# First-layer attention: re-laid aliased SBUF buffers, a new logit-tile schedule for the first head pair, and moved feature-split, reciprocal-store and logit-load work

A Trainium2 kernel in raw Bass, reviewed for correctness before it was run.

## The reference

~~~python
import numpy as np
import jax
import jax.numpy as jnp
def _softmax(x, axis=-1):
    return jax.nn.softmax(x, axis=axis)
def _gelu(x):
    return jax.nn.gelu(x, approximate=True)
def _silu(x):
    return jax.nn.silu(x)
def _sigmoid(x):
    return jax.nn.sigmoid(x)
def _layernorm(x, axis=-1, eps=1e-05):
    m = jnp.mean(x, axis=axis, keepdims=True)
    v = jnp.var(x, axis=axis, keepdims=True)
    return (x - m) / jnp.sqrt(v + eps)
def _scatter_add(tgt, idx, src, axis=0):
    return tgt.at[idx].add(src)
def _segment_sum(src, seg, n):
    return jax.ops.segment_sum(src, seg, n)
kernel_name = 'mk_gnn_ffn_d1_gnn_r8_9b7e7c'
def setup_inputs(seed: int=0):
    np.random.seed(seed)
    _w = jnp.asarray
    def _rec_inputs():
        import jax
        import jax.numpy as jnp
        _gk = jax.random.key(seed)
        x = -0.0001126 + 1 * jax.random.normal(jax.random.fold_in(_gk, 1), (1250, 768), jnp.float32)
        _s = jax.random.randint(jax.random.fold_in(_gk, 2), (10000,), 0, 1250, jnp.int32)
        _d = jax.random.randint(jax.random.fold_in(_gk, 3), (10000,), 0, 1250, jnp.int32)
        _loop = jnp.arange(1250, dtype=jnp.int32)
        src = jnp.concatenate([_s, _d, _loop])
        dst = jnp.concatenate([_d, _s, _loop])
        _o = jnp.argsort(dst, stable=True)
        src = src[_o]
        dst = dst[_o]
        return (x, src, dst)
    x, src, dst = _rec_inputs()
    def _L0_gnn_setup():
        import jax, jax.numpy as jnp
        import numpy as np
        N_NODES = 1250
        NEG_SLOPE = 0.2
        EPS = 1e-16
        def gat_layer(x, W, att_src, att_dst, bias, src, dst, heads, out_ch, concat):
            n = x.shape[0]
            h = (x @ W.T).reshape(n, heads, out_ch)
            a_src = jnp.einsum('nhc,hc->nh', h, att_src)
            a_dst = jnp.einsum('nhc,hc->nh', h, att_dst)
            e = a_src[src] + a_dst[dst]
            e = jax.nn.leaky_relu(e, NEG_SLOPE)
            m = jax.ops.segment_max(e, dst, num_segments=n)
            ex = jnp.exp(e - m[dst])
            denom = jax.ops.segment_sum(ex, dst, num_segments=n)
            alpha = ex / (denom[dst] + EPS)
            msg = alpha[:, :, None] * h[src]
            out = jax.ops.segment_sum(msg, dst, num_segments=n)
            if concat:
                out = out.reshape(n, heads * out_ch)
            else:
                out = out.mean(axis=1)
            return out + bias
        key = jax.random.key(seed)
        ks = jax.random.split(key, 12)
        x = jax.random.normal(ks[0], (N_NODES, 768), dtype=jnp.float32)
        edge_index = jax.random.randint(ks[1], (2, 20000), 0, N_NODES, dtype=jnp.int64)
        s1 = 1.0 / np.sqrt(768.0)
        W1 = jax.random.normal(ks[2], (8 * 128, 768), dtype=jnp.float32) * s1
        att_src1 = jax.random.normal(ks[3], (8, 128), dtype=jnp.float32) * (1.0 / np.sqrt(128.0))
        att_dst1 = jax.random.normal(ks[4], (8, 128), dtype=jnp.float32) * (1.0 / np.sqrt(128.0))
        b1 = jnp.zeros((8 * 128,), dtype=jnp.float32)
        s2 = 1.0 / np.sqrt(1024.0)
        W2 = jax.random.normal(ks[5], (1 * 768, 1024), dtype=jnp.float32) * s2
        att_src2 = jax.random.normal(ks[6], (1, 768), dtype=jnp.float32) * (1.0 / np.sqrt(768.0))
        att_dst2 = jax.random.normal(ks[7], (1, 768), dtype=jnp.float32) * (1.0 / np.sqrt(768.0))
        b2 = jnp.zeros((768,), dtype=jnp.float32)
        return {'x': x, 'edge_index': edge_index, 'W1': W1, 'att_src1': att_src1, 'att_dst1': att_dst1, 'b1': b1, 'W2': W2, 'att_src2': att_src2, 'att_dst2': att_dst2, 'b2': b2}
    _L0_gnn_all = _L0_gnn_setup()
    _L0_gnn_in = {k: v for k, v in _L0_gnn_all.items() if k in ('W1', 'att_src1', 'att_dst1', 'b1', 'W2', 'att_src2', 'att_dst2', 'b2')}
    del _L0_gnn_all
    def _L0_ffn_setup():
        import jax, jax.numpy as jnp
        import numpy as np
        ATOM = {'vm': 0, 'im': 1, 'cm': 2, 'sc': 3, 'cc': 4}
        TASK_PAIRS = [('vm', 'sc'), ('vm', 'cc'), ('im', 'sc'), ('im', 'cc'), ('cm', 'sc'), ('cm', 'cc')]
        SRC_IDX = np.array([[ATOM[l], ATOM[r]] for l, r in TASK_PAIRS], dtype=np.int32)
        DST_IDX = np.array([[ATOM[r], ATOM[l]] for l, r in TASK_PAIRS], dtype=np.int32)
        NCLS = 6
        NATOMS = 5
        def _l2norm(x, eps=1e-12):
            return x / jnp.clip(jnp.linalg.norm(x, axis=-1, keepdims=True), eps)
        key = jax.random.key(seed)
        ks = jax.random.split(key, 12)
        B, NPATCH, D, H = (64, 197, 768, 384)
        std = 0.02
        x = jax.random.normal(ks[0], (B, NCLS + NPATCH, D), dtype=jnp.float32)
        fc1_w = jax.random.normal(ks[1], (H, D), dtype=jnp.float32) * std
        fc1_b = jnp.zeros((H,), jnp.float32)
        fc2_w = jax.random.normal(ks[2], (D, H), dtype=jnp.float32) * std
        fc2_b = jnp.zeros((D,), jnp.float32)
        gate_pair = jax.random.normal(ks[3], (NCLS, 2, D), dtype=jnp.float32) * std
        atom_in_w = jax.random.normal(ks[4], (NATOMS, H, D), dtype=jnp.float32) * std
        atom_in_b = jax.random.normal(ks[5], (NATOMS, H), dtype=jnp.float32) * std
        atom_out_w = jax.random.normal(ks[6], (NATOMS, D, H), dtype=jnp.float32) * std
        atom_out_b = jax.random.normal(ks[7], (NATOMS, D), dtype=jnp.float32) * std
        balance_bias = jnp.zeros((NCLS, 2), jnp.float32)
        return {'x': x, 'fc1_w': fc1_w, 'fc1_b': fc1_b, 'fc2_w': fc2_w, 'fc2_b': fc2_b, 'gate_pair': gate_pair, 'atom_in_w': atom_in_w, 'atom_in_b': atom_in_b, 'atom_out_w': atom_out_w, 'atom_out_b': atom_out_b, 'balance_bias': balance_bias}
    _L0_ffn_all = _L0_ffn_setup()
    _L0_ffn_in = {k: v for k, v in _L0_ffn_all.items() if k in ('fc1_w', 'fc1_b', 'fc2_w', 'fc2_b', 'gate_pair', 'atom_in_w', 'atom_in_b', 'atom_out_w', 'atom_out_b', 'balance_bias')}
    del _L0_ffn_all
    return {'x': x, 'src': src, 'dst': dst, 'L0_gnn_W1': _L0_gnn_in['W1'], 'L0_gnn_att_src1': _L0_gnn_in['att_src1'], 'L0_gnn_att_dst1': _L0_gnn_in['att_dst1'], 'L0_gnn_b1': _L0_gnn_in['b1'], 'L0_gnn_W2': _L0_gnn_in['W2'], 'L0_gnn_att_src2': _L0_gnn_in['att_src2'], 'L0_gnn_att_dst2': _L0_gnn_in['att_dst2'], 'L0_gnn_b2': _L0_gnn_in['b2'], 'L0_ffn_fc1_w': _L0_ffn_in['fc1_w'], 'L0_ffn_fc1_b': _L0_ffn_in['fc1_b'], 'L0_ffn_fc2_w': _L0_ffn_in['fc2_w'], 'L0_ffn_fc2_b': _L0_ffn_in['fc2_b'], 'L0_ffn_gate_pair': _L0_ffn_in['gate_pair'], 'L0_ffn_atom_in_w': _L0_ffn_in['atom_in_w'], 'L0_ffn_atom_in_b': _L0_ffn_in['atom_in_b'], 'L0_ffn_atom_out_w': _L0_ffn_in['atom_out_w'], 'L0_ffn_atom_out_b': _L0_ffn_in['atom_out_b'], 'L0_ffn_balance_bias': _L0_ffn_in['balance_bias']}
def reference(x, src, dst, L0_gnn_W1, L0_gnn_att_src1, L0_gnn_att_dst1, L0_gnn_b1, L0_gnn_W2, L0_gnn_att_src2, L0_gnn_att_dst2, L0_gnn_b2, L0_ffn_fc1_w, L0_ffn_fc1_b, L0_ffn_fc2_w, L0_ffn_fc2_b, L0_ffn_gate_pair, L0_ffn_atom_in_w, L0_ffn_atom_in_b, L0_ffn_atom_out_w, L0_ffn_atom_out_b, L0_ffn_balance_bias):
    import jax
    import jax.numpy as jnp
    def _L0_gnn_ref(x, edge_index, W1, att_src1, att_dst1, b1, W2, att_src2, att_dst2, b2):
        import jax, jax.numpy as jnp
        import numpy as np
        N_NODES = 1250
        NEG_SLOPE = 0.2
        EPS = 1e-16
        def gat_layer(x, W, att_src, att_dst, bias, src, dst, heads, out_ch, concat):
            n = x.shape[0]
            h = (x @ W.T).reshape(n, heads, out_ch)
            a_src = jnp.einsum('nhc,hc->nh', h, att_src)
            a_dst = jnp.einsum('nhc,hc->nh', h, att_dst)
            e = a_src[src] + a_dst[dst]
            e = jax.nn.leaky_relu(e, NEG_SLOPE)
            m = jax.ops.segment_max(e, dst, num_segments=n)
            ex = jnp.exp(e - m[dst])
            denom = jax.ops.segment_sum(ex, dst, num_segments=n)
            alpha = ex / (denom[dst] + EPS)
            msg = alpha[:, :, None] * h[src]
            out = jax.ops.segment_sum(msg, dst, num_segments=n)
            if concat:
                out = out.reshape(n, heads * out_ch)
            else:
                out = out.mean(axis=1)
            return out + bias
        src, dst = (edge_index[0], edge_index[1])
        h = gat_layer(x, W1, att_src1, att_dst1, b1, src, dst, heads=8, out_ch=128, concat=True)
        h = jax.nn.relu(h)
        out = gat_layer(h, W2, att_src2, att_dst2, b2, src, dst, heads=1, out_ch=768, concat=True)
        return out
    def _L0_ffn_ref(x, fc1_w, fc1_b, fc2_w, fc2_b, gate_pair, atom_in_w, atom_in_b, atom_out_w, atom_out_b, balance_bias):
        import jax, jax.numpy as jnp
        import numpy as np
        ATOM = {'vm': 0, 'im': 1, 'cm': 2, 'sc': 3, 'cc': 4}
        TASK_PAIRS = [('vm', 'sc'), ('vm', 'cc'), ('im', 'sc'), ('im', 'cc'), ('cm', 'sc'), ('cm', 'cc')]
        SRC_IDX = np.array([[ATOM[l], ATOM[r]] for l, r in TASK_PAIRS], dtype=np.int32)
        DST_IDX = np.array([[ATOM[r], ATOM[l]] for l, r in TASK_PAIRS], dtype=np.int32)
        NCLS = 6
        NATOMS = 5
        def _l2norm(x, eps=1e-12):
            return x / jnp.clip(jnp.linalg.norm(x, axis=-1, keepdims=True), eps)
        src = jnp.asarray(SRC_IDX)
        dst = jnp.asarray(DST_IDX)
        D = x.shape[-1]
        H = atom_in_w.shape[1]
        cls_tokens = x[:, :NCLS]
        patch_tokens = x[:, NCLS:]
        patch_out = jax.nn.gelu(patch_tokens @ fc1_w.T + fc1_b, approximate=False) @ fc2_w.T + fc2_b
        gate_in = _l2norm(cls_tokens.astype(jnp.float32))
        gate_w = _l2norm(gate_pair.astype(jnp.float32))
        gate_logits = jnp.einsum('bnd,nrd->bnr', gate_in, gate_w) + balance_bias[None]
        route_probs = jax.nn.softmax(gate_logits, axis=-1)
        chosen_route = jnp.argmax(route_probs, axis=-1)
        hid_all = jax.nn.gelu(jnp.einsum('bnd,ahd->bnah', cls_tokens, atom_in_w) + atom_in_b[None, None], approximate=False)
        sh_pair = hid_all[:, jnp.arange(NCLS)[:, None], src, :]
        route_out_w = atom_out_w[dst.reshape(-1)].reshape(NCLS, 2, D, H)
        route_candidates = jnp.einsum('bnrh,nrdh->bnrd', sh_pair, route_out_w) + atom_out_b[dst][None]
        chosen_w = jnp.take_along_axis(route_probs, chosen_route[..., None], axis=-1)
        chosen_cand = jnp.take_along_axis(route_candidates, chosen_route[:, :, None, None], axis=2)[:, :, 0]
        cls_out = chosen_cand * chosen_w.astype(chosen_cand.dtype)
        return jnp.concatenate([cls_out, patch_out], axis=1)
    edge_index = jnp.stack([src, dst])
    x = x + _L0_gnn_ref(_layernorm(x, axis=-1), edge_index, L0_gnn_W1, L0_gnn_att_src1, L0_gnn_att_dst1, L0_gnn_b1, L0_gnn_W2, L0_gnn_att_src2, L0_gnn_att_dst2, L0_gnn_b2)
    x = x + _L0_ffn_ref(_layernorm(x, axis=-1)[None], L0_ffn_fc1_w, L0_ffn_fc1_b, L0_ffn_fc2_w, L0_ffn_fc2_b, L0_ffn_gate_pair, L0_ffn_atom_in_w, L0_ffn_atom_in_b, L0_ffn_atom_out_w, L0_ffn_atom_out_b, L0_ffn_balance_bias)[0]
    return x
_drawn_inputs = setup_inputs
def setup_inputs(seed=0):
    import zlib
    import numpy as np
    out = dict(_drawn_inputs(seed))
    spreads = {'L0_gnn_b1': (0.0, 0.1),
     'L0_gnn_b2': (0.0, 0.1),
     'L0_ffn_fc1_b': (0.0, 0.334),
     'L0_ffn_fc2_b': (0.0, 0.1),
     'L0_ffn_balance_bias': (0.0, 0.8)}
    factors = {'L0_gnn_att_dst1': 5.077,
     'L0_gnn_att_src2': 7.814,
     'L0_gnn_att_dst2': 64.0,
     'L0_ffn_gate_pair': 64.0,
     'L0_ffn_atom_in_w': 8.0,
     'L0_ffn_atom_in_b': 30.805,
     'L0_ffn_atom_out_w': 8.0,
     'L0_ffn_atom_out_b': 64.0}
    for name, (base, spread) in spreads.items():
        noise = np.random.default_rng([zlib.crc32(name.encode()), seed]).standard_normal(out[name].shape)
        drawn = base * np.exp(spread * noise) if base else spread * noise
        out[name] = jnp.asarray(drawn.astype(out[name].dtype))
    for name, factor in factors.items():
        out[name] = (out[name] * factor).astype(out[name].dtype)
    return out
~~~

## The kernel before

This version passed the check below.

Parts that the change does not touch are left out, as marked.

~~~python
from contextlib import ExitStack
import concourse.bass as bass
from concourse import mybir
F32 = mybir.dt.float32
F32R = mybir.dt.float32r
F16 = mybir.dt.float16
I32 = mybir.dt.int32
ACT = mybir.ActivationFunctionType
ALU = mybir.AluOpType
RMAX = bass.bass_isa.ReduceOp.max
N, D = 1250, 768
H, C = 8, 128
HC = H * C
FH = 384
NE = 21250
NP = 125
NT = N // NP
NG = NT // 2
GW = 2 * NP
CE = 125
NCH = NE // CE
NS = NCH // 2
SUB = 5
NW = NT * SUB
WD = N // NW
TRIP = 3
VISIT = 2 * TRIP - 1
NTRIP = (NCH + VISIT - 1) // VISIT
COLS = 2 * NCH + 4
CLOSE = 16
KD, KC, KF = D // 128, HC // 128, FH // 128
HALF = D // 2
NCLS, NATOM = 6, 5
TOK = 32
QW = D // 4
UNIT0, PIECE = 256, 128
UNITS = [range(0, 8), range(8, NATOM * KF)]
SLOPE = 0.2
EPS = 1e-16
LN_EPS = 1e-5
NORM_EPS = 1e-12
FLOOR = -1e29
LATE = 6
BATCHES = 3 * H // 2
TURNED_BANKS = NG * NG * H
PIECES = [0, 834, 1667, 2500]
RING = 5
PART = 0
FIRST = 8 * NP
FUSED = NT - 2
CENTRED = range(0, FUSED)
ROWT = FUSED - 1
ROWN = ROWT * NP
WH = HC + 2 * H
THIRDS = ((6, 0, 352), (7, 352, 704), (5, 704, WH))
HALVES = ((6, 0, 512), (7, 512, HC))
LAST_HALVES = ((4, 0, 512), (7, 512, HC))
LOGIT0 = HC - 704
TURNED = 256
CUT = 112
ROWS = ((0, CUT), (CUT, NP))
TWO = 16 * len(ROWS)
TBANK = [0, 1, 6, 7, 5]
FIRST_TBANK = [0, 1, 2, 3, 5]
SECOND_TBANK = [6, 0, 1, 5, 3]
T5BANK = [[0, 1, 4, 5, 6]] + [[0, 1, 3, 0, 1]] * (NG - 1)
YBANK = [0, 1, 6]
LAST_YBANK = [(1, 3), (4, 5)]
LAST_UP = [(2, 2, 2), (1, 0, 6)]
COLUMN0 = 256
ATOM_SRC = [(0, 3), (0, 4), (1, 3), (1, 4), (2, 3), (2, 4)]
def ds(start, size):
    return bass.ds(start, size)
def alone(engine):
    engine.nop(nofuse=True)
def freed(engine, semaphore, value):
    if not (isinstance(value, int) and value <= 0):
        engine.wait_ge(semaphore, value)
def at(hh, k, lag):
    kk = k - lag
    return (kk // NG) % 2, kk % NG, 2 * NG * hh + kk, 2 * hh + kk // NG
def batch(hh, k, first):
    if k == NG:
        return 3 * hh, 2 * hh, 0, 0, NT
    if k == NG + LATE // 2:
        return 3 * hh + 1, 2 * hh + 1, 1, 0, LATE
    if k == 0 and not first:
        return 3 * hh + -1, 2 * hh + -1, 1, LATE, NT
    if k == 2 * NG:
        return 3 * hh + 2, 2 * hh + 1, 1, LATE, NT
    return None
def blocks(k, first):
    if first and k < 3:
        return [(2 * k, 2 * k + 1)]
    if first and k == 3:
        return [(6,), (7, 8)]
    if k == 0:
        return [(0,), (1, 2)]
    if k == 2 * NG - 1:
        return [(2 * k + 1,)]
    return [(2 * k + 1, 2 * k + 2)]
def moved(hh, kk):
    return 16 * NG * hh + 16 * (kk // 2 - (NG // 2 - kk % 2))
def turned_bank(first, step, b):
    return ((FIRST_TBANK, SECOND_TBANK)[step] if first and step < 2 else TBANK)[b]
def last_in(k, b):
    now = turned_bank(True, k, b)
    for b0 in range(5):
        if turned_bank(True, k - 1, b0) == now:
            return b0 + 1
    return None
def down_bank(i, j):
    return 6 if i < NG - 1 else (2, 4)[j]
def gnn_ffn_kernel(nc, x, src_cols, dst_cols, dst_rows, W1, W1T, as1T, ad1T, b1c, W2, W2T, as2T, ad2T,
                   b2, fc1T, fc1b, fc2T, fc2b, gate_pair, atom_inT, atom_inb, atom_outT, atom_outb,
                   balance, out):
    h1_d = nc.dram_tensor("h1_scratch", (N, HC), F32).ap()
    row_d = nc.dram_tensor("src_logit_rows", (H, 2, N), F32).ap()
    lc_d = nc.dram_tensor("log_count_scratch", (N, N), F32).ap()
    rden_d = nc.dram_tensor("reciprocal_scratch", (H, N), F32).ap()
    ctx = ExitStack()
    with ctx:
        def sb(name, shape, dt=F32, where=ctx):
            return where.enter_context(nc.sbuf_tensor(name, shape, dt))
        def sem(name):
            return ctx.enter_context(nc.semaphore(name))
# ... lines 127 to 169 left out
        lo_ctx.close()
        atom_w.append(sb("atom_w2", [128, KD * FH], F32, two_ctx))
        whole = ExitStack()
        gT = sb("gT", [128, KF, GW], F32, whole)
# ... lines 174 to 197 left out
        vm = sb("vm", [2 * NW, 1], F32, early)
        sixteens = sb("sixteens", [1, SUB], F32, early)
        nf = sb("nf", [1, NT, SUB], F32, early)
        st = sb("st", [1, NT], F32, early)
        off = [sb(f"off{i}", [1, NT, SUB], F32, early) for i in range(2)]
        sw = sb("sw", [1, NT, SUB], F32, early)
        need = [sb(f"need{i}", [1, NT, SUB], F32, early) for i in range(4)]
        offw = sb("offw", [1, NT, SUB], F32, early)
        trip = sb("trip", [1, NT], F32, early)
        trip2 = sb("trip2", [1, NT], F32, early)
        run = [sb(f"run{i}", [1, 20], F32, early) for i in range(5)]
        packed = sb("packed", [1, 2 * NT], F32, early)
        early.close()
        LC = sb("LC", [NP, NT, N])
        p1 = ExitStack()
        iota2 = sb("iota2", [CE, SUB * NP, 2], F16, p1)
        gcol = sb("gcol", [CE, COLS], F32, p1)
        r16 = sb("r16", [CE, COLS], F16, p1)
        g16 = [sb(f"g16_{p}", [CE, COLS], F16, p1) for p in range(2)]
        hotk = [sb(f"hotk{w}", [CE, TRIP, NP, 2], F16, p1) for w in range(SUB)]
        hotr = [sb(f"hotr{w}", [CE, TRIP, GW, 2], F16, p1) for w in range(SUB)]
        LCw = [sb(f"LCw{p}", [NP, SUB * GW], F32, p1) for p in range(2)]
        stats = [sb(f"stats{p}", [NP, 2, 6], F32, p1) for p in range(2)]
        mv = [sb(f"mv{p}", [NP, 2], F32, p1) for p in range(2)]
        var = [sb(f"var{p}", [NP, 1], F32, p1) for p in range(2)]
        rstd = sb("rstd", [NP, NT], F32, p1)
        nmr = [sb(f"nmr{p}", [NP, 1], F32, p1) for p in range(2)]
        xin = [sb(f"xin{p}", [NP, D], F32, p1) for p in range(2)]
        xn = [sb("xn0", [NP, D], F32, p1), None]
        w1_hi = sb("w1_hi", [128, KD, WH], F32R, p1)
        whole = ExitStack()
        w1_sb = sb("w1_sb", [128, KD, WH], F32, whole)
        whole.close()
        w1_lo = sb("w1_lo", [128, KD, WH], F32R, p1)
        xn[1] = sb("xn1", [NP, D], F32, p1)
        xT_hi = [sb(f"xT_hi{p}", [128, KD, NP], F32R, p1) for p in range(2)]
        whole = ExitStack()
        xT = [sb(f"xT{p}", [128, KD, NP], F32, whole) for p in range(2)]
        whole.close()
        xT_lo = [sb(f"xT_lo{p}", [128, KD, NP], F32R, p1) for p in range(2)]
        xT_first = sb("xT_first", [128, KD, NP], F32, p1)
        h1st = [sb(f"h1st{p}", [NP, HC], F32, p1) for p in range(2)]
        rows1 = sb("rows1", [H, 2, N], F32, p1)
        early_exp = sb("early_exp", [NP, 1], F32, p1)
        tile_rows = [sb(f"tile_rows{p}", [2 * H, NP], F32, p1) for p in range(2)]
        cols = [sb(f"cols{p}", [NP, 2 * H], F32, p1) for p in range(2)]
        p1.close()
        p3 = ExitStack()
        asb = [sb("asb0", [128, 2, N], F32, p3), None]
        L = [sb(f"L{r}", [NP, N], F32, p3) for r in range(RING)]
        h1p_neg = [None, sb("h1p_neg1", [NP, 2, C], F32R, p3)]
        PT_lo = [sb(f"PT_lo{p}", [NP, GW], F32R, p3) for p in range(2)]
        pad_ring = sb("pad_ring", [128, 472], F32, p3)
        pad_nadh = sb("pad_nadh", [NP, 2 * 16], F32, p3)
        pad_mx = sb("pad_mx", [NP, 2 * 16], F32, p3)
        nm = [sb(f"nm{q}", [NP, NT], F32, p3) for q in range(2)]
        den = [sb(f"den{q}", [NP, NT], F32, p3) for q in range(2)]
        dn = [sb(f"dn{q}", [NP, NT], F32, p3) for q in range(2)]
        rden = [sb(f"rden{q}", [NP, NT], F32, p3) for q in range(2)]
        h1s = [sb(f"h1s{q}", [NP, NT, C], F32, p3) for q in range(2)]
        rrow = sb("rrow", [NT, NP + 3], F32, p3)
        once = ExitStack()
        rdA = [sb(f"rdA{p}", [C, H, NP], F32, once) for p in range(2)]
        once.close()
        asb[1] = sb("asb1", [128, 2, N], F32, p3)
        h1p_hi = [None, sb("h1p_hi1", [NP, 3, C], F32R, p3)]
        h1p_lo = [None, sb("h1p_lo1", [NP, 3, C], F32R, p3)]
        PT_hi = [sb(f"PT_hi{p}", [NP, 3, GW], F32R, p3) for p in range(2)]
        PT_sum = [sb(f"PT_sum{p}", [NP, 2, GW], F32R, p3) for p in range(2)]
        pad3 = sb("pad3", [128, 184], F32, p3)
        PT = [sb(f"PT{s}", [NP, NT, GW], F32, p3) for s in range(2)]
        once = ExitStack()
        sb("pad_hT", [C, (H - 1) * N], F32, once)
        wrow2 = sb("wrow2", [2, HC], F32, once)
        once.close()
        once = ExitStack()
        sb("pad_hT2", [C, (H - 1) * N], F32, once)
        h1p_hi[0] = sb("h1p_hi0", [NP, 3, C], F32R, once)
        h1p_lo[0] = sb("h1p_lo0", [NP, 3, C], F32R, once)
        h1p_neg[0] = sb("h1p_neg0", [NP, 2, C], F32R, once)
        once.close()
        hT = sb("hT", [C, H, N], F32, p3)
        p3.close()
        p4 = ExitStack()
        w2_ctx = ExitStack()
# ... lines 283 to 330 left out
        bank = [ctx.enter_context(nc.psum_tensor(f"bank{b}", [128, 512], F32)) for b in range(8)]
# ... lines 332 to 394 left out
        def _(sp):
            def load_x(t):
                for a, b in ROWS:
                    sp.dma_start(xin[t % 2][a:b, :], x[t * NP + a:t * NP + b, :]).then_inc(x_in[t % 2], 16)
            def store_lc(t):
                sp.wait_ge(lc_done, t + 1)
                flat = lc_d.rearrange("n m -> (n m)")[t * NP * N:(t + 1) * NP * N]
                for a, b in ROWS:
                    sp.dma_start(flat.rearrange("(w p r) -> p w r", w=SUB, p=NP)[a:b, :, :],
                                 LCw[t % 2][a:b, :].rearrange("p (w r) -> p w r", w=SUB)).then_inc(lc_stored[t % 2], 16)
            def load_lc(t):
                sp.wait_ge(lc_stored[t % 2], TWO * (t // 2 + 1))
                for a, b in ROWS:
                    sp.dma_start(LC[a:b, t, :], lc_d[t * NP + a:t * NP + b, :]).then_inc(lc_in[t // 2], 16)
# ... lines 409 to 436 left out
            def load_features(q, h):
                for a, b in ROWS:
                    sp.dma_start(h1s[q][a:b, :, :], h1_d[:, ds(h * C, C)].rearrange("(s p) c -> p s c", p=NP)[a:b, :, :]
                                 ).then_inc(head_in[q], 16)
            def load_logits(q, h, b):
                c0, c1 = PIECES[b:b + 2]
                row = row_d[ds(h, 1), :, :].rearrange("a b n -> a (b n)")[:, c0:c1]
# ... lines 444 to 451 left out
            for p in range(2):
                sp.wait_ge(h1_stored[p], TWO * (NG - 1))
            sp.wait_ge(xn_ready, NT)
            for a, b in ROWS:
                sp.dma_start(h1s[0][a:b, 0:8, :], h1_d[0:FIRST, 0:C].rearrange("(s p) c -> p s c", p=NP)[a:b, :, :]
                             ).then_inc(head_first, 16)
            sp.wait_ge(h1_stored[0], TWO * NG)
            for a, b in ROWS:
                sp.dma_start(h1s[0][a:b, 8, :], h1_d[FIRST:FIRST + NP, 0:C][a:b, :]).then_inc(head_first, 16)
            store_lc(9)
            load_lc(8)
            for p in range(2):
                sp.wait_ge(h1_stored[p], TWO * NG)
            load_lc(9)
            sp.wait_ge(rows_stored, 32)
            sp.wait_ge(xt_full, NT)
            for b in range(len(PIECES) - 1):
                load_logits(1, 1, b)
            load_features(1, 1)
            sp.wait_ge(wattp, 3)
            sp.dma_start(w2_sb[:, :, 0:D], W2T.rearrange("(k p) n -> p k n", p=128)).then_inc(w2_in, 16)
            def store_reciprocals(m, h, t0, t1):
                sp.wait_ge(rden_rows, m + 1)
                sp.dma_start(rden_d[ds(h, 1), t0 * NP:t1 * NP].rearrange("a (t n) -> (a t) n", t=t1 - t0),
                             rrow[0:t1 - t0, 0:NP]).then_inc(rden_stored, 16)
            def store_even(hh):
                store_reciprocals(3 * hh, 2 * hh, 0, NT)
            def store_odd_first(hh):
                store_reciprocals(3 * hh + 1, 2 * hh + 1, 0, LATE)
            def store_odd_last(hh):
                store_reciprocals(3 * hh + 2, 2 * hh + 1, LATE, NT)
            with sp.Fori(0, H // 2 - 1) as hh:
                for q in range(2):
                    if q == 1:
                        store_odd_first(hh)
                    sp.wait_ge(stt_done, NT * (2 * hh + q) + NT)
                    load_logits(q, 2 * hh + q + 2, 0)
                    (store_even, store_odd_last)[q](hh)
                    for b in range(1, 3):
                        sp.wait_ge(stt_done, NT * (2 * hh + q) + (NT + 2 * b))
                        load_logits(q, 2 * hh + q + 2, b)
                    sp.wait_ge(agg_done, NG * (2 * hh + q) + NG)
                    load_features(q, 2 * hh + q + 2)
            def load_reciprocals(t):
                if t >= 4:
                    sp.wait_ge(scaled, t - 1)
                if t < 2:
                    sp.wait_ge(stt_done, NT * H)
                to = (rdA if t < 2 else rdT)[t % 2]
                sp.dma_start(to[:, :, :], rden_d.rearrange("(a h) n -> a h n", a=1)[:, :, t * NP:(t + 1) * NP]
                             .to_broadcast([C, H, NP])).then_inc(rd_first if t < 2 else rd_in[t % 2], 16)
            store_even(H // 2 - 1)
            store_odd_first(H // 2 - 1)
            sp.wait_ge(rden_stored, 16 * (3 * H // 2 - 1))
            for t in range(2):
                load_reciprocals(t)
# ... lines 508 to 513 left out
            for p in range(2):
                sp.wait_ge(lc_stored[p], TWO * NG)
            def lc_load(n):
                if n > 0:
# ... lines 518 to 582 left out
            sp.dma_start(out[N - NP:N - NP + CUT, HALF:D], x2f[1][0:CUT, HALF:D]).then_inc(out_stored[1], 16)
            sp.wait_ge(out_stored[0], TWO * NG)
            sp.wait_ge(out_stored[1], TWO * (NG + 1))
            sp.wait_ge(cls_stored, 16)
        @block.gpsimd
        def _(pool):
# ... lines 589 to 598 left out
            pool.iota(cidx[:, 1, :], pattern=[[1, 2]], base=1, channel_multiplier=2,
                      allow_small_or_imprecise_dtypes=True).then_inc(consts_made, 1)
            for w in range(SUB):
                pool.memset(sixteens[:, w:w + 1], float(16 ** w)).then_inc(consts_made, 1)
            for j in range(2):
                pool.iota(iota2[:, :, j], pattern=[[1, SUB * NP]], base=0, channel_multiplier=0,
                          allow_small_or_imprecise_dtypes=True).then_inc(consts_made, 1)
            pool.memset(powers[:, 0:1], -0.5).then_inc(powers_set, 1)
# ... lines 607 to 632 left out
            def add_bias(n):
                pool.wait_ge(x5_in, TWO * (n + 1))
                pool.tensor_tensor(x5[:, :], x5[:, :], b2_sb[0:NP, :], ALU.add).then_inc(xb_done, 1)
            def start_out(n):
                i, j = n // 2, n % 2
                if i > 0:
                    pool.wait_ge(out_stored[j], TWO * i)
                pool.tensor_tensor(x2f[j][:, :], x2[j][:, :], fc2b_sb[0:NP, :], ALU.add).then_inc(x2f_done[j], 1)
            def after_x2(n):
                i, j = n // 2, n % 2
                pool.wait_ge(x2_done[j], i + 1)
                if n + 1 < NT:
                    load_x5(n + 1)
                pool.wait_ge(ln_step, 3 * n + 3)
                pool.tensor_tensor(rstd5[j][:, :], var5[j][:, :], powers[:, 0:1], ALU.pow).then_inc(rstd5_ready, 1)
                pool.wait_ge(y_ready, n + 1)
                if n > 0:
                    start_out(n - 1)
                if n + 1 < NT:
                    add_bias(n + 1)
            def lower_by_sum(hh, kk):
                n, p = 2 * NG * hh + kk, kk % 2
                pool.wait_ge(tb_evac, NG * n + 2)
                if not isinstance(n, int) or n > NG + 1:
                    pool.wait_ge(sums_done, n + -(NG + 1))
                alone(pool)
                pool.dma_start(PT_sum[p][:, :, :].bitcast(F32), PT[p][:, 1:3, :]).then_inc(raw_moved, 16)
                pool.wait_ge(raw_moved, 16 * n + (16 - 16 * NG))
                alone(pool)
                pool.dma_start(PT_sum[p][:, :, :].bitcast(F32), PT_hi[p][:, 1:3, :].bitcast(F32), accum_op=ALU.add
                               ).then_inc(lower_moved[p], 16)
                if kk % NG == 0:
                    q = kk // NG % 2
                    pool.wait_ge(features_high, 2 * hh + kk // NG)
                    alone(pool)
                    pool.tensor_tensor(h1p_lo[q][:, 0:2, :], h1s[q][:, 0:2, :], h1p_hi[q][:, 0:2, :].bitcast(F32),
                                       ALU.subtract)
                    pool.tensor_tensor(h1p_lo[q][:, 2, :], h1p_hi[q][:, 2, :].bitcast(F32), h1s[q][:, 2, :],
                                       ALU.subtract)
                    pool.tensor_scalar(h1p_neg[q][:, :, :], h1p_hi[q][:, 1:3, :].bitcast(F32), -1.0, None, ALU.mult
                                       ).then_inc(features_lower, 1)
            for kk in range(NG, 2 * NG):
                lower_by_sum(0, kk)
            with pool.Fori(1, H // 2) as hh:
                for kk in range(2 * NG):
                    lower_by_sum(hh, kk)
            pool.wait_ge(agg_done, NG * H)
            pool.wait_ge(agg_out, NG * H)
            pool.memset(pick[:, :, :, :], 0.0).then_inc(pick_zero, 1)
            load_x5(0)
            pool.wait_ge(bias_in, 16 * 4)
            add_bias(0)
            after_x2(0)
            after_x2(1)
            pool.wait_ge(gate_step, 5)
            pool.tensor_tensor(sr[:, :], sq[:, :], powers[0:NCLS, 1:4], ALU.pow).then_inc(gate_root, 1)
# ... lines 689 to 692 left out
        def _(act):
# ... lines 694 to 696 left out
            act.activation(rstd[:, NT - 1:NT], tiny[:, :], ACT.Ln, bias=tiny[:, 0:1], scale=2.0)
            act.wait_ge(edges_in, 3 * TWO)
            for k in range(0, KD, 2):
                act.dma_start(w1_sb[:, k:k + 2, 0:HC], W1T.rearrange("(k p) n -> p k n", p=128)[:, k:k + 2, :]
                              ).then_inc(w1_in[k // 2], 16)
            act.dma_start(w1n_sb[:, :, :], W1.rearrange("(h c) d -> c h d", c=C)).then_inc(w1n_in, 16)
            def normalise(t):
                p = t % 2
                act.wait_ge(nmr_ready, t - FUSED + 1)
                freed(act, xt_full, t - 1)
                act.activation(xn[p][:, :], xin[p][:, :], ACT.Identity, bias=nmr[p][:, 0:1],
                               scale=rstd[:, t:t + 1]).then_inc(xn_ready, 1)
            def first_turned():
# ... lines 710 to 723 left out
            def log_counts(t):
                act.wait_ge(cnt_full, t + 1)
                freed(act, lc_stored[t % 2], TWO * (t // 2))
                for b in range(3):
                    c0, c1 = b * 2 * GW, min((b + 1) * 2 * GW, SUB * GW)
                    last = act.activation(LCw[t % 2][:, c0:c1], bank[b][0:NP, 0:c1 - c0], ACT.Ln,
                                          bias=tiny[:, 0:1], scale=2.0)
                last.then_inc(ln_done, 1)
            def features_out(t):
                act.wait_ge(h1_full, t + 1)
                freed(act, h1_stored[t % 2], TWO * (t // 2))
                pieces = THIRDS if t < FUSED else LAST_HALVES if t == NT - 1 else HALVES
                scale = 1.0
# ... lines 737 to 739 left out
                if t == NT - 1:
                    act.activation(h1s[0][:, t, :], bank[pieces[0][0]][0:NP, 0:C], ACT.Copy, scale=1.0
                                   ).then_inc(head_in[0], TWO)
                for b, c0, c1 in pieces:
                    c1 = min(c1, HC)
# ... lines 745 to 752 left out
            def centre_first():
                act.wait_ge(stat_step, 3)
                act.activation(xn[0][:, :], xin[0][:, :], ACT.Identity, bias=nmr[0][:, 0:1], scale=1.0).then_inc(xn_ready, 1)
            def means(t):
                p = t % 2
                act.wait_ge(x_in[p], TWO * (t // 2 + 1))
                act.wait_ge(stat_step, 4)
                freed(act, xt_full, t - 1)
                act.activation(xn[p][:, :], xin[p][:, :], ACT.Identity, bias=0.0, scale=1.0,
                               accum_out=mv[p][:, 0:1]).then_inc(mean_step, 1)
                act.wait_ge(mean_step, 2 * t - 1)
                act.activation(stats[p][:, 0, 0:1], mv[p][:, 0:1], ACT.Copy, scale=-1.0 / D).then_inc(mean_step, 1)
                act.wait_ge(mean_step, 2 * t)
            def centre(t):
# ... lines 767 to 770 left out
                freed(act, rstd_ready, 2 * t - 4)
                act.activation(xin[p][:, :], xn[p][:, :], ACT.Square, accum_out=mv[p][:, 1:2]).then_inc(sq_ready, 1)
            def squares(t):
                p = t % 2
# ... lines 775 to 781 left out
            def load_x(t):
                act.wait_ge(sq_ready, t - 2)
                for a, b in ROWS:
                    act.dma_start(xin[t % 2][a:b, :], x[t * NP + a:t * NP + b, :]).then_inc(x_in[t % 2], 16)
            centre_first()
            first_turned()
# ... lines 788 to 803 left out
            for i in range(2, NT):
# ... lines 805 to 811 left out
                if i + 2 in CENTRED:
                    means(i + 2)
                    centre(i + 2)
                    if i + 4 < NT:
                        load_x(i + 4)
                elif i + 2 < NT:
                    normalise(i + 2)
                store_h1(i - 1)
# ... lines 820 to 836 left out
            def evac(hh, k, first=False, last=False):
                lag = 1
                if (first and k < lag) or (last and k - lag >= 2 * NG):
                    return
                q, g, n, h = at(hh, k, lag)
                for b in range(5):
# ... lines 843 to 848 left out
                    if b == PART // 2 and not (first and k - lag < NG):
                        act.copy(PT_hi[(k - lag) % 2][:, 0:2, :],
                                 turned[0:NP, 0:2 * GW].rearrange("p (s n) -> p s n", s=2))
                        act.activation(PT[(k - lag) % 2][:, 1, :], turned[0:NP, GW:2 * GW], ACT.Copy, scale=-1.0
                                       ).then_inc(tb_evac, 1)
                    elif b == 1 and not (first and k - lag < NG):
                        act.copy(PT[(k - lag) % 2][:, 2:4, :],
                                 turned[0:NP, 0:2 * GW].rearrange("p (s n) -> p s n", s=2))
                        act.activation(PT_hi[(k - lag) % 2][:, 2, :], turned[0:NP, 0:GW], ACT.Copy, scale=-1.0
                                       ).then_inc(tb_evac, 1)
                    else:
                        act.copy(PT[(k - lag) % 2][:, 2 * b:2 * b + 2, :],
                                 turned[0:NP, 0:2 * GW].rearrange("p (s n) -> p s n", s=2)).then_inc(tb_evac, 1)
            def part_higher(hh, k, first=False, last=False):
                if last or k % NG or (first and k == 0):
                    return
                q, g, n, h = at(hh, k, 0)
                act.wait_ge(head_in[q], TWO * (hh + 1))
                act.copy(h1p_hi[q][:, :, :], h1s[q][:, 0:3, :]).then_inc(features_high, 1)
            def rows_out_of(hh, k, first=False, last=False):
                b = batch(hh, k, first)
                if b is None:
                    return
                m, h, q, t0, t1 = b
                act.wait_ge(rden_turned, m + 1)
                freed(act, rden_stored, 16 * m)
                act.copy(rrow[0:t1 - t0, 0:NP], bank[4][0:t1 - t0, 0:NP]).then_inc(rden_rows, 1)
            def sums_out(hh, k, first=False, last=False):
                lag = 3
                if (first and k < lag) or (last and k - lag >= 2 * NG):
                    return
                q, g, n, h = at(hh, k, lag)
                if first and k == lag:
                    for p in range(2):
                        act.wait_ge(h1_stored[p], TWO * NG)
                    act.wait_ge(rows_stored, 32)
                if first and k - lag < NG:
# ... lines 886 to 913 left out
            act.wait_ge(tb_full, NG * NG * H)
            act.wait_ge(stt_done, NT * H)
            def w2_higher(ks):
                for k in ks:
# ... lines 918 to 924 left out
            def tile_of_hT(p, i):
                freed(act, h2_full, 2 * i + (p - 1))
                act.wait_ge(relu_done, 2 * i + (p + 1))
                alone(act)
                act.copy(h1Tt_hi[p][:, :, :], hT[:, :, ds((2 * i + p) * NP, NP)]).then_inc(tile_ready, 1)
            def h2_out(p, i):
# ... lines 931 to 943 left out
            for p in range(2):
                act.wait_ge(lc_stored[p], TWO * NG)
            act.wait_ge(agg_out, NG * H)
            act.wait_ge(agg_done, NG * H)
# ... lines 948 to 1068 left out
        def _(pe):
# ... lines 1070 to 1280 left out
            def aggregate(hh, k, first=False, last=False):
# ... lines 1282 to 1287 left out
                if first and k == lag:
                    pe.wait_ge(head_first, 2 * TWO)
                elif g == 0:
                    pe.wait_ge(head_in[q], TWO * (hh + 1))
                if not (first and k - lag < 2):
                    pe.wait_ge(agg_out, n + -1)
                sums = bank[2 + p][:, 0:GW]
                plain = first and k - lag < NG
                for s in range(NT):
                    if first and k == lag and s == 8:
                        pe.wait_ge(head_in[q], TWO * (hh + 1))
                    if plain or s > 2:
                        mm = pe.matmul(sums, h1s[q][:, s, :], PT[p][:, s, :], start=(s == (0 if plain else 3)), stop=(plain and s == NT - 1))
                if not plain:
                    if g == 0:
                        pe.wait_ge(features_lower, h)
                    pe.wait_ge(lower_done, n + (1 - NG))
                    for s in range(3):
# ... lines 1306 to 1310 left out
            def moved_parts(hh, k, first=False, last=False):
# ... lines 1312 to 1318 left out
                pe.matmul(sums, h1p_neg[q][:, 0, :], PT_sum[p][:, 0, :], start=False, stop=False)
                pe.matmul(sums, h1p_hi[q][:, 2, :], PT_sum[p][:, 1, :], start=False, stop=True).then_inc(sums_done, 1)
            def turn_reciprocals(hh, k, first=False, last=False):
                b = batch(hh, k, first)
# ... lines 1323 to 1435 left out
            TERMS = {"hh": (PT5_hi, h2_hi), "hl": (PT5_hi, h2_lo), "lh": (PT5_lo, h2_hi)}
# ... lines 1437 to 1624 left out
        def _(dve):
            def first_statistics():
                dve.wait_ge(x_in[0], TWO)
                for b in range(2):
                    s = dve.bn_stats(stats[0][:, b, :], xin[0][:, b * HALF:(b + 1) * HALF])
# ... lines 1630 to 1636 left out
            dve.memset(attz[:, :, :], 0.0).then_inc(attz_set, 1)
            dve.wait_ge(edges_in, 3 * TWO)
            chunks = dsr[:, :].rearrange("s (j e) -> s j e", j=2)
            dve.tensor_reduce(cmin[:, :], chunks, mybir.AxisListType.X, ALU.min).then_inc(span_step, 1)
# ... lines 1641 to 1708 left out
            def local_rows(t):
                dve.tensor_scalar(g16[t % 2][:, :], gcol[:, :], -float(t * SUB * NP), None, ALU.add).then_inc(g16_set, 1)
            def plan_of(t):
                aways = dve.value_load(plan[0:1, t:t + 1], min_val=0, max_val=(1 << 4 * SUB) - 1)
# ... lines 1713 to 1809 left out
            for k in range(KD):
# ... lines 1811 to 1815 left out
                dve.tensor_tensor(w1_lo[:, k, 0:HC], w1_sb[:, k, 0:HC], w1_hi[:, k, 0:HC].bitcast(F32),
                                  ALU.subtract).then_inc(w1_lo_done, 1)
            dve.wait_ge(wattp, 1)
            for c in range(4):
# ... lines 1820 to 1879 left out
                dve.wait_ge(dn_done, m + 1)
                dve.reciprocal(rden[q][:, t0:t1], dn[q][:, t0:t1]).then_inc(rden_ready, 1)
            def logits(hh, k, first=False, last=False):
                if last:
                    return
                for tiles in blocks(k, first):
                    for s in tiles:
                        q, t, h, n = s // NT % 2, s % NT, 2 * hh + s // NT, 2 * NT * hh + s
                        if t == 0:
                            if first and s == 0:
                                dve.wait_ge(asb_first, 16)
                            else:
                                dve.wait_ge(asb_in[q], 16 * (len(PIECES) - 1) * (hh + q))
                        if not (first and s < RING):
                            dve.wait_ge(tb_full, NG * (2 * NG * hh + ((s - RING) // 2 + 1)))
                        elif s in (3, 4):
                            dve.wait_ge(lc_stored[s - 3], TWO * NG)
                        dve.scalar_tensor_tensor(L[s % RING][:, :], asb[q][0:NP, 1, :],
                                                 nad1[:, ds(h, 1), t:t + 1].rearrange("p h t -> p (h t)"),
                                                 asb[q][0:NP, 0, :], ALU.add, ALU.max).then_inc(stt_done, 1)
                    if tiles[-1] == blocks(k, first)[-1][-1]:
                        reciprocals(hh, k, first=first)
                    for s in tiles:
                        q, t, n = s // NT % 2, s % NT, 2 * NT * hh + s
                        dve.wait_ge(stt_done, n + 1)
                        if first and s < NT and s % 2 == 0:
                            dve.wait_ge(lc_in[s // 2], 2 * TWO)
                        alone(dve)
                        dve.tensor_tensor_reduce(out=L[s % RING][:, :], in0=L[s % RING][:, :], in1=LC[:, t, :], scale=-1.0,
                                                 scalar=-FLOOR, op0=ALU.add, op1=ALU.min,
                                                 accum_out=nm[q][:, t:t + 1]).then_inc(max_done, 1)
            def lower_part(hh, k, first=False, last=False):
                lag = 1
                if (first and k - lag < NG) or (last and k - lag >= 2 * NG):
                    return
                q, g, n, h = at(hh, k, lag)
# ... lines 1916 to 1919 left out
                dve.tensor_tensor(PT_lo[p][:, :], bank[turned_bank(first, k - lag, PART // 2)][0:NP, 0:GW],
                                  PT_hi[p][:, 0, :].bitcast(F32), ALU.subtract).then_inc(lower_done, 1)
            def step(hh, k, **at_end):
                logits(hh, k, **at_end)
# ... lines 1924 to 1936 left out
            def w2_lower(ks):
                for k in ks:
                    dve.wait_ge(hi_done, k + 1)
                    dve.tensor_tensor(w2_lo[:, k, :], w2_sb[:, k, :], w2_hi[:, k, :].bitcast(F32), ALU.subtract
                                      ).then_inc(lo_done, 1)
            def scale(p, i):
# ... lines 1943 to 1963 left out
            for p in range(2):
                dve.wait_ge(lc_stored[p], TWO * NG)
            def h2_out(p, i):
                t = 2 * i + p
# ... lines 1968 to 1981 left out
            def tile_lower(p, i):
                dve.wait_ge(tile_ready, 2 * i + (p + 1))
                dve.tensor_tensor(h1Tt_lo[p][:, :, :], hT[:, :, ds((2 * i + p) * NP, NP)],
                                  h1Tt_hi[p][:, :, :].bitcast(F32), ALU.subtract).then_inc(tile_lo_done, 1)
            tile_lower(0, 0)
            tile_lower(1, 0)
# ... lines 1988 to 2005 left out
            def lower_5(i):
                for b in range(5):
                    dve.wait_ge(tb_evac, TURNED_BANKS + 5 * i + b + 1)
                    dve.tensor_tensor(PT5_lo[:, 2 * b:2 * b + 2, :],
                                      bank[T5BANK[i][b]][0:NP, 0:2 * GW].rearrange("p (s n) -> p s n", s=2),
                                      PT5_hi[:, 2 * b:2 * b + 2, :].bitcast(F32), ALU.subtract).then_inc(t5_evac, 1)
            def reciprocals_5(i):
                dve.wait_ge(exp_done, NG * H + 2 * i + 2)
# ... lines 2014 to 2016 left out
            def mask_5(n):
                j = n % 2
                dve.wait_ge(slope5, n + 1)
                dve.tensor_tensor(L5[j][:, :], L5[j][:, :], as2[:, :], ALU.max).then_inc(stt_done, 1)
                dve.wait_ge(stt_done, NT * H + n + 1)
                dve.wait_ge(lct_in, TWO * (n + 1))
                alone(dve)
                dve.tensor_tensor_reduce(out=L5[j][:, :], in0=L5[j][:, :], in1=LCt[:, :], scale=1.0,
# ... lines 2025 to 2028 left out
            def norm_5(i, j, first=False):
# ... lines 2030 to 2052 left out
                dve.tensor_scalar(y5[j][:, :], x2[j][:, :], mv5[j][:, 0:1], rstd5[j][:, 0:1],
                                  ALU.subtract, ALU.mult).then_inc(y_ready, 1)
            def lower_gelu(i):
                dve.wait_ge(gelu_done, 2 * i + 1)
# ... lines 2057 to 2060 left out
            def lower_last(j):
                columns = slice(j * NP, (j + 1) * NP)
                for ms in (((0, 1, 2),), ((0,), (1,), (2,)))[j]:
                    dve.wait_ge(gelu_kept, NG + (0, ms[0] + 1)[j])
                    part = slice(ms[0], ms[-1] + 1)
                    dve.tensor_tensor(gT_lo[:, part, columns], gT[:, part, columns], gT_hi[:, part, columns].bitcast(F32),
                                      ALU.subtract).then_inc(gelu_lower, 1)
            def lower_fc2():
                for m in range(KF):
# ... lines 2070 to 2190 left out
def kernel(**inputs):
# ... lines 2192 to 2224 left out
    for name, value in fed.items():
        value = np.ascontiguousarray(value)
        arrays[f"in_{name}"] = value
        args.append(nc.dram_tensor(f"in_{name}", value.shape, mybir.dt.from_np(value.dtype), kind="ExternalInput").ap())
    out = nc.dram_tensor("out_0", (N, D), F32, kind="ExternalOutput").ap()
# ... lines 2230 to 2233 left out
~~~

## The change

The change lets the first head's logits start with less waiting on the log-count stores. `LCw1` swaps places with `xin0`, so ring buffer `L[4]` no longer lies over the late log-count staging buffer and its wait can go. The first five steps take two logit tiles each. The negated high features move from GpSimd to ScalarE, GpSimd computes the low features before its DMAs, and SP issues the second logit piece before the reciprocal store. Pads are resized so that `PT` and the buffers after it keep their places.

~~~diff
--- before.py
+++ after.py
@@ -89,14 +89,12 @@
     if k == 2 * NG:
         return 3 * hh + 2, 2 * hh + 1, 1, LATE, NT
     return None
 def blocks(k, first):
-    if first and k < 3:
+    if first and k < NG:
         return [(2 * k, 2 * k + 1)]
-    if first and k == 3:
-        return [(6,), (7, 8)]
-    if k == 0:
-        return [(0,), (1, 2)]
+    if k == 0 or first and k == NG:
+        return [(2 * k,), (2 * k + 1, 2 * k + 2)]
     if k == 2 * NG - 1:
         return [(2 * k + 1,)]
     return [(2 * k + 1, 2 * k + 2)]
 def moved(hh, kk):
@@ -215,15 +213,17 @@
         r16 = sb("r16", [CE, COLS], F16, p1)
         g16 = [sb(f"g16_{p}", [CE, COLS], F16, p1) for p in range(2)]
         hotk = [sb(f"hotk{w}", [CE, TRIP, NP, 2], F16, p1) for w in range(SUB)]
         hotr = [sb(f"hotr{w}", [CE, TRIP, GW, 2], F16, p1) for w in range(SUB)]
-        LCw = [sb(f"LCw{p}", [NP, SUB * GW], F32, p1) for p in range(2)]
+        LCw = [sb("LCw0", [NP, SUB * GW], F32, p1)]
+        xin = [sb("xin0", [NP, D], F32, p1)]
         stats = [sb(f"stats{p}", [NP, 2, 6], F32, p1) for p in range(2)]
         mv = [sb(f"mv{p}", [NP, 2], F32, p1) for p in range(2)]
         var = [sb(f"var{p}", [NP, 1], F32, p1) for p in range(2)]
         rstd = sb("rstd", [NP, NT], F32, p1)
         nmr = [sb(f"nmr{p}", [NP, 1], F32, p1) for p in range(2)]
-        xin = [sb(f"xin{p}", [NP, D], F32, p1) for p in range(2)]
+        LCw.append(sb("LCw1", [NP, SUB * GW], F32, p1))
+        xin.append(sb("xin1", [NP, D], F32, p1))
         xn = [sb("xn0", [NP, D], F32, p1), None]
         w1_hi = sb("w1_hi", [128, KD, WH], F32R, p1)
         whole = ExitStack()
         w1_sb = sb("w1_sb", [128, KD, WH], F32, whole)
@@ -246,11 +246,12 @@
         asb = [sb("asb0", [128, 2, N], F32, p3), None]
         L = [sb(f"L{r}", [NP, N], F32, p3) for r in range(RING)]
         h1p_neg = [None, sb("h1p_neg1", [NP, 2, C], F32R, p3)]
         PT_lo = [sb(f"PT_lo{p}", [NP, GW], F32R, p3) for p in range(2)]
-        pad_ring = sb("pad_ring", [128, 472], F32, p3)
+        h1p_lo = [None, sb("h1p_lo1", [NP, 3, C], F32R, p3)]
+        pad_ring = sb("pad_ring", [128, 88], F32, p3)
         pad_nadh = sb("pad_nadh", [NP, 2 * 16], F32, p3)
-        pad_mx = sb("pad_mx", [NP, 2 * 16], F32, p3)
+        pad_mx = sb("pad_mx", [NP, 2 * 16 + 304], F32, p3)
         nm = [sb(f"nm{q}", [NP, NT], F32, p3) for q in range(2)]
         den = [sb(f"den{q}", [NP, NT], F32, p3) for q in range(2)]
         dn = [sb(f"dn{q}", [NP, NT], F32, p3) for q in range(2)]
         rden = [sb(f"rden{q}", [NP, NT], F32, p3) for q in range(2)]
@@ -260,12 +261,11 @@
         rdA = [sb(f"rdA{p}", [C, H, NP], F32, once) for p in range(2)]
         once.close()
         asb[1] = sb("asb1", [128, 2, N], F32, p3)
         h1p_hi = [None, sb("h1p_hi1", [NP, 3, C], F32R, p3)]
-        h1p_lo = [None, sb("h1p_lo1", [NP, 3, C], F32R, p3)]
         PT_hi = [sb(f"PT_hi{p}", [NP, 3, GW], F32R, p3) for p in range(2)]
         PT_sum = [sb(f"PT_sum{p}", [NP, 2, GW], F32R, p3) for p in range(2)]
-        pad3 = sb("pad3", [128, 184], F32, p3)
+        pad3 = sb("pad3", [128, 264], F32, p3)
         PT = [sb(f"PT{s}", [NP, NT, GW], F32, p3) for s in range(2)]
         once = ExitStack()
         sb("pad_hT", [C, (H - 1) * N], F32, once)
         wrow2 = sb("wrow2", [2, HC], F32, once)
@@ -485,12 +485,12 @@
                     if q == 1:
                         store_odd_first(hh)
                     sp.wait_ge(stt_done, NT * (2 * hh + q) + NT)
                     load_logits(q, 2 * hh + q + 2, 0)
+                    sp.wait_ge(stt_done, NT * (2 * hh + q) + (NT + 2))
+                    load_logits(q, 2 * hh + q + 2, 1)
                     (store_even, store_odd_last)[q](hh)
-                    for b in range(1, 3):
-                        sp.wait_ge(stt_done, NT * (2 * hh + q) + (NT + 2 * b))
-                        load_logits(q, 2 * hh + q + 2, b)
+                    load_logits(q, 2 * hh + q + 2, 2)
                     sp.wait_ge(agg_done, NG * (2 * hh + q) + NG)
                     load_features(q, 2 * hh + q + 2)
             def load_reciprocals(t):
                 if t >= 4:
@@ -651,8 +651,16 @@
                 if n + 1 < NT:
                     add_bias(n + 1)
             def lower_by_sum(hh, kk):
                 n, p = 2 * NG * hh + kk, kk % 2
+                if kk % NG == 0:
+                    q = kk // NG % 2
+                    pool.wait_ge(features_high, 2 * hh + kk // NG)
+                    alone(pool)
+                    pool.tensor_tensor(h1p_lo[q][:, 0:2, :], h1s[q][:, 0:2, :], h1p_hi[q][:, 0:2, :].bitcast(F32),
+                                       ALU.subtract)
+                    pool.tensor_tensor(h1p_lo[q][:, 2, :], h1p_hi[q][:, 2, :].bitcast(F32), h1s[q][:, 2, :],
+                                       ALU.subtract).then_inc(features_lower, 1)
                 pool.wait_ge(tb_evac, NG * n + 2)
                 if not isinstance(n, int) or n > NG + 1:
                     pool.wait_ge(sums_done, n + -(NG + 1))
                 alone(pool)
@@ -660,18 +668,8 @@
                 pool.wait_ge(raw_moved, 16 * n + (16 - 16 * NG))
                 alone(pool)
                 pool.dma_start(PT_sum[p][:, :, :].bitcast(F32), PT_hi[p][:, 1:3, :].bitcast(F32), accum_op=ALU.add
                                ).then_inc(lower_moved[p], 16)
-                if kk % NG == 0:
-                    q = kk // NG % 2
-                    pool.wait_ge(features_high, 2 * hh + kk // NG)
-                    alone(pool)
-                    pool.tensor_tensor(h1p_lo[q][:, 0:2, :], h1s[q][:, 0:2, :], h1p_hi[q][:, 0:2, :].bitcast(F32),
-                                       ALU.subtract)
-                    pool.tensor_tensor(h1p_lo[q][:, 2, :], h1p_hi[q][:, 2, :].bitcast(F32), h1s[q][:, 2, :],
-                                       ALU.subtract)
-                    pool.tensor_scalar(h1p_neg[q][:, :, :], h1p_hi[q][:, 1:3, :].bitcast(F32), -1.0, None, ALU.mult
-                                       ).then_inc(features_lower, 1)
             for kk in range(NG, 2 * NG):
                 lower_by_sum(0, kk)
             with pool.Fori(1, H // 2) as hh:
                 for kk in range(2 * NG):
@@ -863,8 +861,9 @@
                 if last or k % NG or (first and k == 0):
                     return
                 q, g, n, h = at(hh, k, 0)
                 act.wait_ge(head_in[q], TWO * (hh + 1))
+                act.activation(h1p_neg[q][:, :, :], h1s[q][:, 1:3, :], ACT.Copy, scale=-1.0)
                 act.copy(h1p_hi[q][:, :, :], h1s[q][:, 0:3, :]).then_inc(features_high, 1)
             def rows_out_of(hh, k, first=False, last=False):
                 b = batch(hh, k, first)
                 if b is None:
@@ -1891,10 +1890,10 @@
                             else:
                                 dve.wait_ge(asb_in[q], 16 * (len(PIECES) - 1) * (hh + q))
                         if not (first and s < RING):
                             dve.wait_ge(tb_full, NG * (2 * NG * hh + ((s - RING) // 2 + 1)))
-                        elif s in (3, 4):
-                            dve.wait_ge(lc_stored[s - 3], TWO * NG)
+                        elif s == 3:
+                            dve.wait_ge(lc_stored[0], TWO * NG)
                         dve.scalar_tensor_tensor(L[s % RING][:, :], asb[q][0:NP, 1, :],
                                                  nad1[:, ds(h, 1), t:t + 1].rearrange("p h t -> p (h t)"),
                                                  asb[q][0:NP, 0, :], ALU.add, ALU.max).then_inc(stt_done, 1)
                     if tiles[-1] == blocks(k, first)[-1][-1]:
~~~

## The check

The check is the build for the chip, then a run in the instruction-level simulator with its race detector on. The run must end, and the outputs must be finite and agree with the reference within bounds. The ways it can end:

A. it passes
B. a data race: two accesses to the same memory (SBUF, PSUM or DRAM) that nothing orders, a PSUM bank conflict among them
C. a semaphore race: a wait that different increments can meet, or an increment or clear that is not ordered with a wait and can change what the wait sees
D. deadlock or hang: instructions wait on each other for ever, whether the build finds the cycle, the simulator stops, or the run times out
E. NaN or inf turns up in an output or on the way
F. wrong values: finite, but they differ from the reference by more than the check allows
G. a read of memory that was never written or still holds another tile's data, or an access out of bounds
H. the build refuses the kernel: no space, an operand or instruction that the hardware rules do not allow, or a check of the builder such as low-precision accumulation
I. the chip stops the program with an error

## The review, before the run

**Tile schedule.** With `first`, `blocks` gives 0-1, 2-3, 4-5, 6-7, 8-9, then 10 and 11-12, 13-14, 15-16, 17-18, 19. Each tile appears once, and group k's two tiles exist by step k. Ring waits: s=9 needs 15 of `tb_full` (groups 0 to 2), and s=11 and s=12 need 20 (groups 0 to 3). All come from earlier steps, so there is no cycle. The reciprocals at k=5 need exps 0 to 9, whose masks finish in step 4.

**SP loop.** Piece 2 loses its `NT + 2 * b` wait. `asb[q]` is free once the head's ten `stt_done` have arrived, and that wait stays. `store_even` and `store_odd_last` wait on rows that need no later SP load. Counts are unchanged.

**`h1p_neg` on ScalarE.** It reads only `h1s`. The following copy increments `features_high`, GpSimd waits on that and increments `features_lower`, and PE waits on that. The write-after-read order is the one `h1p_hi` already relied on, since `moved_parts` reads `h1p_neg` before `h1p_hi`. Negation before rounding gives the same value.

**`h1p_lo` earlier on GpSimd.** `features_high` follows `head_in`, which follows `agg_done` of the head that last used this slot. Safe if `agg_done` covers those reads, as the `h1p_hi` rewrite already needs.

**Aliasing between p1 and p3.** Both regions start after `LC`. Offsets below are from there, in bytes, with sizes rounded up to 32.
- p1: `LCw0` 28576–33576, `xin0` 33600–36672, small statistics to 37056, `LCw1` 37056–42056, `xin1` from 42080, `xn0` from 45152.
- p3: `L[3]` 25088–30088, `L[4]` 30112–35112, `h1p_neg1` from 35136, `PT_lo` 36160–38208, `h1p_lo1` to 39744, pads to 41568, then `nm`, `den`, `dn`, `rden` 41568–42080, `h1s[0]` from 42080.
- `h1s[0]` lands exactly on `xin1`, which supports the rounding. PT's start is unchanged.

`L[4]` now covers part of `LCw0` and `xin0`. The wait at s=3 on `lc_stored[0]` covers the former, and `xin0`'s last tile should be long consumed.

`h1s[0]` tiles 6 and 7 now cover the start of `xn0`, which holds tile 8. Their load waits for h1 of tiles 0 to 7 and for `xn_ready`. That is safe if PE turns tile 8 before tile 7's features, which is likely but not shown.

**Least trusted place: `nm` and `den` over the tail of `LCw1`.** `nm[0]` is at 41568–41608, which is columns 1128 to 1137 of `LCw[1]`. `den[0]` is at 41696. Before the change `nm` lay over `xin0`.

`store_lc(9)` reads all of `LCw[1]` by DMA, and `lc_stored[1]` reaching `TWO * NG` shows the read is over. VectorE writes `accum_out=nm[q][:, t:t + 1]` already at s=0, after waiting for `asb_first` and `lc_in[0]`. `lc_in[0]` covers only log-count tiles 0 and 1.

The old wait on `lc_stored[1]` at s=4 is deleted, and it would have come too late for s=0 anyway. The first visible chain to that store is `lc_in[4]` at s=8, through `load_lc(9)`. So `nm` columns 0 to 7, and ScalarE's early sums in `den`, have no visible order against the store. The old waits at s=3 and s=4 suggest that `asb_first` implies neither `lc_stored`. The Trainium skill's "DMA: Bandwidth & Descriptors" names the completion semaphore as the ordering a kernel author has.

This is a write-after-read race, and it could also put statistics into the stored log counts. It would be harmless if hidden code behind `asb_first` waits for that store.

Chances: A 22, B 68, C 2, D 3, E 1, F 2, G 1, H 1, I 0.

Forecast: B

## The result

The version failed with a data race.

~~~text
RaceCondition: Single-core race (core 0)
READ(LCw1) without proper synchronization with prior op WRITE(nm0) which is DVE instruction #234, but this READ is only synchronized with DVE instructions through #225. The current op is SDMA packets on HWDGE queue of SP (qSPDynamicHW) engines 0,1,2,3,4,5,6,7,8,9,10,11,12,13,14,15 (#63 on engine 0).
Prior Instruction I-9618 : DVE TENSOR_TENSOR_REDUCE_ADD_MIN out=[dt.float32@L0_set:[[1250, 125], [1, 1250]], dt.float32@nm0_set:[[10, 125], [1, 1]]] in=[dt.float32@L0_set:[[1250, 125], [1, 1250]], dt.float32@LC_set:[[12500, 125], [1, 1250]], 100000000000000000000000000000, -1] isa_opcode=174 verify=True op_name=TENSOR_TENSOR_REDUCE_ADD_MIN rd1_en=True subdim=0 shape=CustomDveShape.TTSS imm2=0.0 row=1 perf_max=0 stateful=False 
Current Instruction I-144 :  SP DMACopy wait:S[lc_done]>=10 out=[dt.float32@log_count_scratch_set+1406250:[[250, 112], [31250, 5], [1, 250]]] in=[dt.float32@LCw1_set:[[1250, 112], [250, 5], [1, 250]]] queue=qSPDynamicHW mode=Copy oob_is_err=True cce_op=AluOpType.bypass single_packet=False ant_dge_precooked=True  update:S[lc_stored1]+=16
~~~

## The repair

A later version passed the same check. Against the failing version:

~~~diff
--- before.py
+++ after.py
@@ -244,33 +244,33 @@
         p1.close()
         p3 = ExitStack()
         asb = [sb("asb0", [128, 2, N], F32, p3), None]
         L = [sb(f"L{r}", [NP, N], F32, p3) for r in range(RING)]
         h1p_neg = [None, sb("h1p_neg1", [NP, 2, C], F32R, p3)]
         PT_lo = [sb(f"PT_lo{p}", [NP, GW], F32R, p3) for p in range(2)]
         h1p_lo = [None, sb("h1p_lo1", [NP, 3, C], F32R, p3)]
         pad_ring = sb("pad_ring", [128, 88], F32, p3)
         pad_nadh = sb("pad_nadh", [NP, 2 * 16], F32, p3)
-        pad_mx = sb("pad_mx", [NP, 2 * 16 + 304], F32, p3)
+        pad_mx = sb("pad_mx", [NP, 2 * 16 + 432], F32, p3)
         nm = [sb(f"nm{q}", [NP, NT], F32, p3) for q in range(2)]
         den = [sb(f"den{q}", [NP, NT], F32, p3) for q in range(2)]
         dn = [sb(f"dn{q}", [NP, NT], F32, p3) for q in range(2)]
         rden = [sb(f"rden{q}", [NP, NT], F32, p3) for q in range(2)]
         h1s = [sb(f"h1s{q}", [NP, NT, C], F32, p3) for q in range(2)]
         rrow = sb("rrow", [NT, NP + 3], F32, p3)
         once = ExitStack()
         rdA = [sb(f"rdA{p}", [C, H, NP], F32, once) for p in range(2)]
         once.close()
         asb[1] = sb("asb1", [128, 2, N], F32, p3)
         h1p_hi = [None, sb("h1p_hi1", [NP, 3, C], F32R, p3)]
         PT_hi = [sb(f"PT_hi{p}", [NP, 3, GW], F32R, p3) for p in range(2)]
         PT_sum = [sb(f"PT_sum{p}", [NP, 2, GW], F32R, p3) for p in range(2)]
-        pad3 = sb("pad3", [128, 264], F32, p3)
+        pad3 = sb("pad3", [128, 136], F32, p3)
         PT = [sb(f"PT{s}", [NP, NT, GW], F32, p3) for s in range(2)]
         once = ExitStack()
         sb("pad_hT", [C, (H - 1) * N], F32, once)
         wrow2 = sb("wrow2", [2, HC], F32, once)
         once.close()
         once = ExitStack()
         sb("pad_hT2", [C, (H - 1) * N], F32, once)
         h1p_hi[0] = sb("h1p_hi0", [NP, 3, C], F32R, once)
         h1p_lo[0] = sb("h1p_lo0", [NP, 3, C], F32R, once)
~~~

## Which parts matter

Each of these was run through the same check:

- only the part of the repair at lines 253 to 253 (from `pad_mx = sb("pad_mx", [NP, 2 * 16 + 304], F32, p3)`) of the failing version: was refused by the build ("AssertionError: ran out of SBUF while allocating tensor hT (dt.float32[128, 8, 1250]); need 40000B, have 39664B (base=189680, top=229344) /   line 2229, in kernel: gnn_ffn_kernel(nc, *args, out) /   line 279, in gnn_ffn_kernel: hT = sb("hT", [C, H, N], F32, p3)")
- only the part of the repair at lines 267 to 267 (from `pad3 = sb("pad3", [128, 264], F32, p3)`) of the failing version: failed with a data race, as before

## Why

The fault is in the allocation lines. The change puts `LCw.append(sb("LCw1", [NP, SUB * GW], F32, p1))` where `xin0` used to be, and sizes `pad_mx` as `2 * 16 + 304`. The p1 and p3 regions share addresses. Measured in bytes from the first rounded-up start after `LC`, with starts rounded up to 32, the failing version has:

- p1: `LCw1` holds 37056 to 42056 and `xin1` starts at 42080.
- p3: `pad_mx` starts at 40224 and takes 1344 bytes. So `nm[0]` is 41568 to 41608, and `nm`, `den`, `dn` and `rden` all fall in 41568 to 42080. `h1s[0]` starts at 42080.

Hence `nm[0]` lies on columns 1128 to 1137 of `LCw[1]`. In the version before, `nm[0]` was at 40352, inside `xin0` (39008 to 42080).

The tool names the two sides. The DMA writes `log_count_scratch` at 1406250, which is 9 × 125 × 1250, waits for `lc_done` at 10 and covers 112 rows. That is the first piece of `store_lc(9)`, which reads all 1250 columns of `LCw[1]`. The VectorE instruction writes `nm0` at offset 0 from `L0` and `LC` tile 0. It is the masking of s=0, with `accum_out=nm[q][:, t:t + 1]`.

SP issues `store_lc(9)` late, behind `sp.wait_ge(h1_stored[0], TWO * NG)`. The store is ordered only after VectorE instruction #225, and the write to `nm0` is #234. On the other side, s=0 visibly waits for `asb_first` and `lc_in[0]`, and neither shows that this store has finished. The checker recorded the write first and the read second.

The deleted wait on `lc_stored[1]` at s=4 is not the cause. Tile 0 is masked in step 0, while s=4 belongs to step 2, in both versions of `blocks`. That wait could not have held back the write to `nm0`.

The repair has two lines. Growing `pad_mx` to `2 * 16 + 432` adds 512 bytes, so `nm[0]` starts at 42080, just past `LCw1`. The four small groups and the start of `h1s[0]` now lie over `xin1`. The overlap of these groups with `LCw1` is gone, so this is a cure and not a silencing.

Shrinking `pad3` from 264 to 136 gives the 512 bytes back, so `PT` and `hT` stay where they were. It has no part in removing the race, but without it the kernel does not fit. The runs agree. `pad3` alone fails with the race as before, since it stands after `nm`. `pad_mx` alone is refused at `hT`, which needs 40000 bytes and has 39664. That run never reached the simulator, so the cure by `pad_mx` rests on the addresses and on the pair passing.

The tile schedule, the SP reordering, the GpSimd and ScalarE moves and the smaller wait at s=3 are untouched by the repair, and the repaired version passes with them.

The evidence does not settle what fills `asb_first`, or which chain orders the last reads of `xin1` before `nm`. The passing run shows only that the check accepts that order. The addresses are worked out from the declarations. The refused build supports the 32-byte rounding: its base 189680 is 10000 bytes, one `PT`, above a multiple of 32. Whether the writes to `den` would have been reported next was not run.

## On a chip

It could do harm on a chip. The Trainium skill's page "Trainium Architecture — The Big Picture" says that engines run independently and that unsynchronised access to the same memory is a real hazard. By the code, if VectorE writes first, the store carries negated maxima into the scratch for log-count tile 9, and `load_lc(9)` brings them back as finite wrong log counts. No run on a chip is shown.

## The review in hindsight

The review forecast B and named the place. The deciding step was to lay out both aliased regions in bytes, which gave "`nm[0]` is at 41568–41608, which is columns 1128 to 1137 of `LCw[1]`". It then looked for the first writer of those bytes instead of stopping at the large buffers. It found that VectorE writes `accum_out` "already at s=0".

It also separated the deleted wait from the cause by saying that the wait "would have come too late for s=0 anyway". The repair agrees, since it moves the buffer and does not bring the wait back.

Two other places it left open were not the fault. Of `L[4]` over `xin0` it said that the last tile "should be long consumed". It also noted that `h1s[0]` over `xn0` depended on an order not shown. In the repaired version `L[4]` still lies over `xin0`, and `h1s[0]` starts 512 bytes later, so one more of its tiles lies over `xn0`. That version passes. No real flaw shows in the step that carried the forecast.

## What to carry to other kernels

When two phases share addresses and a buffer is moved, compute the byte range of every buffer on both sides, down to statistics a few words wide. For each new overlap, find the first writer of the new owner on each engine and the last reader and writer of the old one, DMAs included, and name the wait that joins them. A wait on the large neighbour at a later tile does not protect a small buffer written at the first tile. When a pad grows to move a buffer, check that the region still fits: here the larger pad alone was refused by the build.
